# Condition weights: one gather per slot, spread through a DRAM scratch tensor, with w1 tiles no longer buffered in a ring

A Trainium2 kernel in raw Bass, reviewed for correctness before it was run.

## The reference

~~~python
import numpy as np
import jax
import jax.numpy as jnp
def _softmax(x, axis=-1):
    return jax.nn.softmax(x, axis=axis)
def _gelu(x):
    return jax.nn.gelu(x, approximate=True)
def _silu(x):
    return jax.nn.silu(x)
def _sigmoid(x):
    return jax.nn.sigmoid(x)
def _layernorm(x, axis=-1, eps=1e-05):
    m = jnp.mean(x, axis=axis, keepdims=True)
    v = jnp.var(x, axis=axis, keepdims=True)
    return (x - m) / jnp.sqrt(v + eps)
def _scatter_add(tgt, idx, src, axis=0):
    return tgt.at[idx].add(src)
def _segment_sum(src, seg, n):
    return jax.ops.segment_sum(src, seg, n)
kernel_name = 'mk_cond_resid_d2_seqx_r8_4d8286'
def setup_inputs(seed: int=0):
    np.random.seed(seed)
    _w = jnp.asarray
    def _rec_inputs():
        import jax
        import jax.numpy as jnp
        _rk = jax.random.key(seed)
        x = -0.000125 + 0.9999 * jax.random.normal(jax.random.fold_in(_rk, 1), (64, 32, 512), jnp.float32)
        _lenS = 32 - jax.random.randint(jax.random.fold_in(_rk, 7), (64,), 0, max(1, 32 // 4) + 1, jnp.int32)
        _lenS2 = 32 - jax.random.randint(jax.random.fold_in(_rk, 8), (64,), 0, max(1, 32 // 4) + 1, jnp.int32)
        itok_B_3_7 = jax.random.randint(jax.random.fold_in(_rk, 11), (64,), 3, 8, jnp.int32)
        itok_B_0_15 = jax.random.randint(jax.random.fold_in(_rk, 12), (64,), 0, 16, jnp.int32)
        return (x, itok_B_3_7, itok_B_0_15)
    x, itok_B_3_7, itok_B_0_15 = _rec_inputs()
    def _L0_cond_setup():
        import jax, jax.numpy as jnp
        import numpy as np
        MAX_LORAS, OUT, IN = (8, 512, 512)
        B, S = (4, 256)
        key = jax.random.key(seed)
        k1, k2, k3 = jax.random.split(key, 3)
        x = jax.random.normal(k1, (B, S, IN), dtype=jnp.float32)
        weight = jax.random.normal(k2, (MAX_LORAS, OUT, IN), dtype=jnp.float32) * 0.02
        adapter_ids = jax.random.randint(k3, (B,), 0, MAX_LORAS, dtype=jnp.int32)
        return {'x': x, 'weight': weight, 'adapter_ids': adapter_ids}
    _L0_cond_all = _L0_cond_setup()
    _L0_cond_in = {k: v for k, v in _L0_cond_all.items() if k in ('weight',)}
    del _L0_cond_all
    def _L1_cond_setup():
        import jax, jax.numpy as jnp
        import numpy as np
        B, C, T = (64, 32, 512)
        S, D = (16, 32)
        key = jax.random.key(seed)
        k1, k2, k3 = jax.random.split(key, 3)
        x = jax.random.normal(k1, (B, C, T), dtype=jnp.float32)
        condition = jax.random.randint(k2, (B,), 0, S, dtype=jnp.int64)
        bound = float(np.sqrt(6.0 / C))
        weights = jax.random.uniform(k3, (S, C, D), dtype=jnp.float32, minval=-bound, maxval=bound)
        return {'x': x, 'condition': condition, 'weights': weights}
    _L1_cond_all = _L1_cond_setup()
    _L1_cond_in = {k: v for k, v in _L1_cond_all.items() if k in ('weights',)}
    del _L1_cond_all
    return {'x': x, 'itok_B_3_7': itok_B_3_7, 'itok_B_0_15': itok_B_0_15, 'L0_cond_weight': _L0_cond_in['weight'], 'L1_cond_weights': _L1_cond_in['weights']}
def reference(x, itok_B_3_7, itok_B_0_15, L0_cond_weight, L1_cond_weights):
    import jax
    import jax.numpy as jnp
    def _L0_cond_ref(x, weight, adapter_ids):
        import jax, jax.numpy as jnp
        import numpy as np
        MAX_LORAS, OUT, IN = (8, 512, 512)
        B, S = (4, 256)
        w = weight[adapter_ids]
        return jnp.einsum('bsi,boi->bso', x, w)
    def _L1_cond_ref(x, condition, weights):
        import jax, jax.numpy as jnp
        import numpy as np
        B, C, T = (64, 32, 512)
        S, D = (16, 32)
        W = weights[condition]
        return jnp.einsum('bct,bcd->bdt', x, W)
    x = x + _L0_cond_ref(x, L0_cond_weight, itok_B_3_7)
    x = x + _L1_cond_ref(x, itok_B_0_15, L1_cond_weights)
    return x
_drawn_inputs = setup_inputs
def setup_inputs(seed=0):
    import zlib
    import numpy as np
    out = dict(_drawn_inputs(seed))
    spreads = {}
    factors = {}
    for name, (base, spread) in spreads.items():
        noise = np.random.default_rng([zlib.crc32(name.encode()), seed]).standard_normal(out[name].shape)
        drawn = base * np.exp(spread * noise) if base else spread * noise
        out[name] = jnp.asarray(drawn.astype(out[name].dtype))
    for name, factor in factors.items():
        out[name] = (out[name] * factor).astype(out[name].dtype)
    return out
~~~

## The kernel before

This version passed the check below.

~~~python
from contextlib import ExitStack
import concourse.bass as bass
import numpy as np
from concourse import mybir
F32 = mybir.dt.float32
BF16 = mybir.dt.bfloat16
F32R = mybir.dt.float32r
I32 = mybir.dt.int32
U32 = mybir.dt.uint32
ALU = mybir.AluOpType
AX = mybir.AxisListType
P = 128
BATCH, CH, STEPS = 64, 32, 512
ADAPTERS, CONDS = 8, 16
ROWS = BATCH * CH
SLOTS = P // CH
CHUNKS = STEPS // P
MIN_TILES = BATCH // SLOTS
MAX_TILES = (BATCH + ADAPTERS * (SLOTS - 1)) // SLOTS
GROUP = 4
LOOPS = (MIN_TILES - GROUP) // GROUP
C_SLOT = 0
C_BEFORE = C_SLOT + MAX_TILES * SLOTS
C_XROW = C_BEFORE + BATCH
C_WROW = C_XROW + 1
C_IDENT = C_WROW + 1
C_MASK = C_IDENT + P
C_BLOCK = C_MASK + SLOTS
C_END = C_BLOCK + CH
M_USED = 0
M_N_USED = M_USED + ADAPTERS
M_N_TILES = M_N_USED + 1
M_PLACE = M_N_TILES + 1
M_END = M_PLACE + MAX_TILES
def constants():
    c = np.zeros((P, C_END), np.float32)
    row = np.arange(P)
    c[:, C_SLOT:C_BEFORE] = np.arange(MAX_TILES * SLOTS)
    c[:, C_BEFORE:C_XROW] = np.arange(BATCH) < row[:, None]
    c[:, C_XROW] = ROWS + row % CH
    c[:, C_WROW] = row % CH
    c[:, C_IDENT:C_MASK] = np.eye(P)
    c[:, C_MASK:C_BLOCK] = row[:, None] // CH == np.arange(SLOTS)
    c[:, C_BLOCK:C_END] = row[:, None] % CH == np.arange(CH)
    return c
def build(nc, x, ids, w0, w1, const, out):
    with ExitStack() as ctx:
        def sb(name, shape, dt=F32):
            return ctx.enter_context(nc.sbuf_tensor(name, shape, dt))
        def sem(name):
            return ctx.enter_context(nc.semaphore(name))
        w_raw = sb("w_raw", [P, GROUP, CHUNKS * STEPS])
        w_hi = sb("w_hi", [P, ADAPTERS, CHUNKS * STEPS], F32R)
        w_lo = sb("w_lo", [P, ADAPTERS, CHUNKS * STEPS], F32R)
        x_tile = sb("x_tile", [P, GROUP, STEPS])
        w1_rows = sb("w1_rows", [P, GROUP, CH])
        w1_eye = sb("w1_eye", [P, 2, CH])
        block = sb("block", [P, 2, P])
        u_hi = sb("u_hi", [P, 2, CHUNKS * P], F32R)
        u_lo = sb("u_lo", [P, 2, CHUNKS * P], F32R)
        z_tile = sb("z_tile", [P, 2, STEPS])
        cst = sb("cst", [P, C_END])
        idt = sb("idt", [BATCH, 2 + BATCH], I32)
        ones = sb("ones", [BATCH, P], BF16)
        ones_row = sb("ones_row", [P, ADAPTERS])
        onehot = sb("onehot", [BATCH, ADAPTERS], BF16)
        below = sb("below", [BATCH, ADAPTERS])
        same_before = sb("same_before", [BATCH, BATCH])
        rank = sb("rank", [BATCH, 1])
        batch_at = sb("batch_at", [BATCH, SLOTS, P], BF16)
        cond_at = sb("cond_at", [BATCH, SLOTS, P], BF16)
        tiles = sb("tiles", [P, ADAPTERS], I32)
        tiles_end = sb("tiles_end", [1, ADAPTERS])
        present = sb("present", [1, ADAPTERS])
        places_end = sb("places_end", [1, ADAPTERS])
        named = sb("named", [1, ADAPTERS])
        at_place = sb("at_place", [1, ADAPTERS, ADAPTERS])
        base_terms = sb("base_terms", [BATCH, ADAPTERS])
        base = sb("base", [BATCH, 1])
        in_slot = sb("in_slot", [BATCH, MAX_TILES * SLOTS], BF16)
        x_index = sb("x_index", [P, MAX_TILES], U32)
        w1_index = sb("w1_index", [P, MAX_TILES], U32)
        last_tile = sb("last_tile", [1, 1])
        tile_no = sb("tile_no", [1, MAX_TILES])
        ended = sb("ended", [1, MAX_TILES, ADAPTERS])
        meta = sb("meta", [1, M_END], I32)
        counts_ps = ctx.enter_context(nc.psum_tensor("counts_ps", [P, ADAPTERS], F32))
        batch_ps = ctx.enter_context(nc.psum_tensor("batch_ps", [P, MAX_TILES], F32))
        cond_ps = ctx.enter_context(nc.psum_tensor("cond_ps", [P, MAX_TILES], F32))
        u_ps = [ctx.enter_context(nc.psum_tensor(f"u_ps{i}", [P, CHUNKS * P], F32)) for i in range(2)]
        z_ps = [ctx.enter_context(nc.psum_tensor(f"z_ps{i}", [P, STEPS], F32)) for i in range(2)]
        tables_landed = sem("tables_landed")
        rest_landed = sem("rest_landed")
        chunk_landed = [sem(f"chunk_landed{i}") for i in range(CHUNKS)]
        raw_landed = [sem(f"raw_landed{i}") for i in range(GROUP)]
        x_landed = [sem(f"x_landed{i}") for i in range(GROUP)]
        w1_landed = [sem(f"w1_landed{i}") for i in range(GROUP)]
        rows_asked = sem("rows_asked")
        rows_zeroed = sem("rows_zeroed")
        table_step = sem("table_step")
        onehot_ready = sem("onehot_ready")
        counts_ready = sem("counts_ready")
        in_slot_ready = sem("in_slot_ready")
        batch_ready = sem("batch_ready")
        cond_ready = sem("cond_ready")
        zeroed = sem("zeroed")
        cond_zeroed = sem("cond_zeroed")
        batch_at_ready = sem("batch_at_ready")
        cond_at_ready = sem("cond_at_ready")
        used_ready = sem("used_ready")
        index_ready = sem("index_ready")
        meta_ready = sem("meta_ready")
        eye_added = sem("eye_added")
        w_hi_ready = sem("w_hi_ready")
        w_split = sem("w_split")
        w1_eye_ready = sem("w1_eye_ready")
        block_ready = sem("block_ready")
        u_ready = sem("u_ready")
        u_hi_ready = sem("u_hi_ready")
        u_split = sem("u_split")
        z_ready = sem("z_ready")
        z_copied = sem("z_copied")
        z_stored = [sem(f"z_stored{i}") for i in range(2)]
        def const_of(start, width, rows=P):
            return cst[0:rows, start:start + width]
        def entry(eng, at, largest, least=0):
            return eng.value_load(meta[0:1, at:at + 1] if isinstance(at, int) else meta[0:1, bass.ds(at, 1)],
                                  min_val=least, max_val=largest)
        def split_count(k):
            return CHUNKS + k
        def hi_count(k, h):
            return CHUNKS + 2 * (k - 1) + h + 1
        def half_of(h):
            return slice(h * CHUNKS // 2 * STEPS, (h + 1) * CHUNKS // 2 * STEPS)
        def weight(parts, k, h):
            return parts[:, k, half_of(h)]
        def weight_after(g, r):
            return r + 1 if isinstance(g, int) else GROUP + r + 1
        def slot_rows(at):
            rows = at[:].rearrange("b j (i c) -> b (j i) c", c=CH)
            return rows[:, 0:SLOTS * SLOTS:SLOTS + 1, :]
        def known(g, r, least):
            return not isinstance(g, int) or GROUP * g + r >= least
        def pair_uses(g, r):
            return 2 * g + r // 2
        prog = ctx.enter_context(nc.Block())
        @prog.sync
        def _(sp):
            sp.dma_start(cst[:, 0:C_IDENT], const[:, 0:C_IDENT]).then_inc(tables_landed, 16)
            sp.dma_start(idt[:], ids).then_inc(tables_landed, 16)
            sp.dma_start(cst[:, C_IDENT:C_END], const[:, C_IDENT:C_END]).then_inc(rest_landed, 16)
            sp.wait_ge(used_ready, 1)
            which = entry(sp, M_USED, ADAPTERS - 1)
            for c in range(CHUNKS):
                sp.dma_start(w_raw[:, 0, c * STEPS:(c + 1) * STEPS],
                             w0[bass.ds(which, 1), :, c * STEPS:(c + 1) * STEPS].rearrange("a p n -> p (a n)")
                             ).then_inc(chunk_landed[c], 16)
            sp.wait_ge(meta_ready, 1)
            n_used = entry(sp, M_N_USED, ADAPTERS, 1)
            def load_from(k):
                with sp.If(n_used > k):
                    if k >= GROUP:
                        sp.wait_ge(w_split, split_count(k - GROUP))
                    sp.wait_ge(rows_asked, 2 if k == 1 else k + 2)
                    which = entry(sp, M_USED + k, ADAPTERS - 1)
                    sp.dma_start(w_raw[:, k % GROUP, :],
                                 w0[bass.ds(which, 1)].rearrange("a p n -> p (a n)")
                                 ).then_inc(raw_landed[k % GROUP], 16)
                    if k + 1 < ADAPTERS:
                        load_from(k + 1)
            load_from(1)
        @prog.gpsimd
        def _(pool):
            nc.gpsimd.memset(batch_at[:], 0.0).then_inc(zeroed, 1)
            nc.gpsimd.memset(ones[:], 1.0)
            pool.wait_ge(zeroed, 1)
            nc.gpsimd.iota(slot_rows(batch_at), pattern=[[0, SLOTS], [0, CH]], base=-BATCH,
                           channel_multiplier=1,
                           allow_small_or_imprecise_dtypes=True).then_inc(batch_at_ready, 1)
            nc.gpsimd.memset(x_tile[:], 0.0).then_inc(rows_zeroed, 1)
            pool.wait_ge(rows_zeroed, 1)
            def gather_x(t):
                if t >= GROUP:
                    pool.wait_ge(u_ready, t - GROUP + 1)
                nc.gpsimd.indirect_dma_start(
                    x_tile[:, t % GROUP, :], None, x,
                    bass.IndirectOffsetOnAxis(ap=x_index[:, t:t + 1], axis=0),
                    bounds_check=ROWS - 1, oob_is_err=False,
                    engine_sem=rows_asked).then_inc(x_landed[t % GROUP], 16)
            def gather_w1(t):
                if t >= GROUP:
                    pool.wait_ge(w1_eye_ready, t - GROUP + 1)
                nc.gpsimd.indirect_dma_start(
                    w1_rows[:, t % GROUP, :], None, w1,
                    bass.IndirectOffsetOnAxis(ap=w1_index[:, t:t + 1], axis=0),
                    bounds_check=CONDS * CH - 1, oob_is_err=False).then_inc(w1_landed[t % GROUP], 16)
            def scatter(t):
                pool.wait_ge(z_copied, t + 1)
                nc.gpsimd.indirect_dma_start(
                    out, bass.IndirectOffsetOnAxis(ap=x_index[:, t:t + 1], axis=0),
                    z_tile[:, t % 2, :], None,
                    bounds_check=ROWS - 1, oob_is_err=False).then_inc(z_stored[t % 2], 16)
            def step(t):
                gather_x(t + GROUP)
                gather_w1(t + GROUP)
                if t >= 1:
                    scatter(t - 1)
            def from_tile(t):
                def finish():
                    for last in range(t - 1, t + GROUP):
                        scatter(last)
                    for parity in range(2):
                        pool.wait_ge(z_stored[parity], 16 * ((t + GROUP + 1 - parity) // 2))
                if t + GROUP == MAX_TILES:
                    finish()
                    return
                with pool.If(n_tiles > t + GROUP):
                    step(t)
                    from_tile(t + 1)
                with pool.Else():
                    finish()
            pool.wait_ge(index_ready, 1)
            gather_x(0)
            pool.wait_ge(index_ready, 2)
            gather_w1(0)
            for t in range(1, GROUP):
                gather_x(t)
                gather_w1(t)
            for t in range(MIN_TILES - GROUP):
                step(t)
            pool.wait_ge(meta_ready, 1)
            n_tiles = entry(pool, M_N_TILES, MAX_TILES, MIN_TILES)
            from_tile(MIN_TILES - GROUP)
        @prog.scalar
        def _(act):
            act.wait_ge(cond_zeroed, 1)
            act.wait_ge(tables_landed, 32)
            nc.scalar.copy(slot_rows(cond_at),
                           idt[:, 1:2].unsqueeze(2).broadcast_to([BATCH, SLOTS, CH])).then_inc(cond_at_ready, 1)
            def weight_hi(k):
                act.wait_ge(eye_added, split_count(k))
                for h in range(2):
                    nc.scalar.copy(weight(w_hi, k, h), w_raw[:, k % GROUP, half_of(h)]).then_inc(w_hi_ready, 1)
            def u_high(g, r):
                act.wait_ge(u_ready, GROUP * g + r + 1)
                nc.scalar.copy(u_hi[:, r % 2, :], u_ps[r % 2][:]).then_inc(u_hi_ready, 1)
            def z_out(g, r):
                act.wait_ge(z_ready, GROUP * g + r + 1)
                if known(g, r, 2):
                    act.wait_ge(z_stored[r % 2], 16 * pair_uses(g, r))
                nc.scalar.copy(z_tile[:, r % 2, :], z_ps[r % 2][:]).then_inc(z_copied, 1)
            def step(g, r, weights=True):
                if known(g, r, 1):
                    z_out(g, r - 1)
                u_high(g, r + 1)
                if weights:
                    with act.If(n_used > GROUP * g + r + 1):
                        weight_hi(weight_after(g, r))
            def from_tile(t):
                def finish():
                    z_out(0, t - 1)
                    z_out(0, t)
                if t + 1 == MAX_TILES:
                    finish()
                    return
                with act.If(n_tiles > t + 1):
                    step(0, t, weights=False)
                    from_tile(t + 1)
                with act.Else():
                    finish()
            for c in range(CHUNKS):
                act.wait_ge(eye_added, c + 1)
                at = slice(c * STEPS, (c + 1) * STEPS)
                nc.scalar.copy(w_hi[:, 0, at], w_raw[:, 0, at]).then_inc(w_hi_ready, 1)
            u_high(0, 0)
            act.wait_ge(meta_ready, 1)
            n_used = entry(act, M_N_USED, ADAPTERS, 1)
            n_tiles = entry(act, M_N_TILES, MAX_TILES, MIN_TILES)
            for r in range(GROUP):
                step(0, r)
            with act.Fori(1, LOOPS) as g:
                for r in range(GROUP):
                    step(g, r, weights=GROUP + r + 1 < ADAPTERS)
            for t in range(GROUP * LOOPS, MIN_TILES - 1):
                step(0, t, weights=False)
            from_tile(MIN_TILES - 1)
        @prog.vector
        def _(dve):
            marked = [0]
            def mark(ins):
                marked[0] += 1
                ins.then_inc(table_step, 1)
                return marked[0]
            def after(step):
                dve.wait_ge(table_step, step)
            v = nc.vector
            v.memset(cond_at[:], 0.0).then_inc(cond_zeroed, 1)
            ones_set = mark(v.memset(ones_row[:], 1.0))
            dve.wait_ge(tables_landed, 32)
            adapter_no = const_of(C_SLOT, ADAPTERS, BATCH)
            v.tensor_scalar(onehot[:], adapter_no, idt[:, 0:1], None, ALU.is_equal).then_inc(onehot_ready, 1)
            mark(v.tensor_scalar(below[:], adapter_no, idt[:, 0:1], None, ALU.is_lt))
            ranked = mark(v.scalar_tensor_tensor(same_before[:], idt[:, 2:2 + BATCH], idt[:, 0:1],
                                                 const_of(C_BEFORE, BATCH, BATCH), ALU.is_equal, ALU.mult,
                                                 accum_out=rank[:]))
            dve.wait_ge(counts_ready, 1)
            tiled = mark(v.tensor_scalar(tiles[:], counts_ps[:], 1.0 / SLOTS, 0.5 - 0.5 / SLOTS,
                                         ALU.mult, ALU.add))
            seen = mark(v.tensor_scalar(present[:], counts_ps[0:1, :], 0.0, None, ALU.is_gt))
            after(tiled)
            based = mark(v.scalar_tensor_tensor(base_terms[:], tiles[0:BATCH, :], float(SLOTS), below[:],
                                                ALU.mult, ALU.mult, accum_out=base[:]))
            after(seen)
            placed = mark(v.tensor_tensor_scan(places_end[:], ones_row[0:1, :], present[:], 0.0,
                                               ALU.mult, ALU.add))
            after(based)
            v.tensor_scalar(in_slot[:], const_of(C_SLOT, MAX_TILES * SLOTS, BATCH), rank[:], base[:],
                            ALU.subtract, ALU.is_equal).then_inc(in_slot_ready, 1)
            naming = mark(v.tensor_tensor(named[:], present[:], const_of(C_SLOT, ADAPTERS, 1), ALU.mult))
            sq = [1, ADAPTERS, ADAPTERS]
            after(placed)
            matched = mark(v.tensor_tensor(at_place[:],
                                           const_of(C_SLOT + 1, ADAPTERS, 1).unsqueeze(2).broadcast_to(sq),
                                           places_end[:].unsqueeze(1).broadcast_to(sq), ALU.is_equal))
            tiled_to = mark(v.tensor_tensor_scan(tiles_end[:], ones_row[0:1, :], tiles[0:1, :], 0.0,
                                                 ALU.mult, ALU.add))
            after(matched)
            matched = mark(v.tensor_tensor(at_place[:], at_place[:],
                                           named[:].unsqueeze(1).broadcast_to(sq), ALU.mult))
            dve.wait_ge(batch_ready, 1)
            v.tensor_scalar(x_index[:], batch_ps[:], float(CH), const_of(C_XROW, 1), ALU.mult,
                            ALU.add).then_inc(index_ready, 1)
            after(matched)
            with nc.allow_low_precision(reason="small whole numbers"):
                v.tensor_reduce(meta[:, M_USED:M_USED + ADAPTERS], at_place[:], AX.X,
                                ALU.add).then_inc(used_ready, 1)
            dve.wait_ge(cond_ready, 1)
            v.tensor_scalar(w1_index[:], cond_ps[:], float(CH), const_of(C_WROW, 1), ALU.mult,
                            ALU.add).then_inc(index_ready, 1)
            after(tiled_to)
            lasting = mark(v.tensor_scalar(last_tile[:], tiles_end[:, ADAPTERS - 1:ADAPTERS], -1.0, None,
                                           ALU.add))
            mark(v.tensor_copy(meta[:, M_N_TILES:M_N_TILES + 1], tiles_end[:, ADAPTERS - 1:ADAPTERS]))
            mark(v.tensor_copy(meta[:, M_N_USED:M_N_USED + 1], places_end[:, ADAPTERS - 1:ADAPTERS]))
            after(lasting)
            after(mark(v.tensor_scalar(tile_no[:], const_of(C_SLOT, MAX_TILES, 1), last_tile[:], None, ALU.min)))
            wide = [1, MAX_TILES, ADAPTERS]
            after(mark(v.tensor_tensor(ended[:], tiles_end[:].unsqueeze(1).broadcast_to(wide),
                                       tile_no[:].unsqueeze(2).broadcast_to(wide), ALU.is_le)))
            after(mark(v.tensor_tensor(ended[:], ended[:], present[:].unsqueeze(1).broadcast_to(wide),
                                       ALU.mult)))
            with nc.allow_low_precision(reason="small whole numbers"):
                v.tensor_reduce(meta[:, M_PLACE:M_PLACE + MAX_TILES], ended[:], AX.X,
                                ALU.add).then_inc(meta_ready, 1)
            def diag_blocks(buf, chunks):
                blocks = w_raw[:, buf, :].rearrange("p (m c) -> p m c", c=P)
                return blocks[:, chunks.start * (CHUNKS + 1):(chunks.stop - 1) * (CHUNKS + 1) + 1:CHUNKS + 1, :]
            def add_eye(buf, chunks=range(CHUNKS)):
                diag = diag_blocks(buf, chunks)
                v.tensor_tensor(diag, diag, const_of(C_IDENT, P).unsqueeze(1).broadcast_to([P, len(chunks), P]),
                                ALU.add).then_inc(eye_added, 1)
            def weight_eye(k):
                uses = k // GROUP if k % GROUP == 0 else k // GROUP + 1
                dve.wait_ge(raw_landed[k % GROUP], 16 * uses)
                add_eye(k % GROUP)
            def weight_lo(k):
                for h in range(2):
                    dve.wait_ge(w_hi_ready, hi_count(k, h))
                    last = v.tensor_tensor(weight(w_lo, k, h), w_raw[:, k % GROUP, half_of(h)],
                                           weight(w_hi, k, h).bitcast(F32), ALU.subtract)
                last.then_inc(w_split, 1)
            def chunk_lo(c):
                dve.wait_ge(w_hi_ready, c + 1)
                at = slice(c * STEPS, (c + 1) * STEPS)
                v.tensor_tensor(w_lo[:, 0, at], w_raw[:, 0, at], w_hi[:, 0, at].bitcast(F32),
                                ALU.subtract).then_inc(w_split, 1)
            def diagonal(g, r):
                t, buf = GROUP * g + r, r % GROUP
                dve.wait_ge(w1_landed[buf], 16 * (g + r // GROUP + 1))
                v.tensor_tensor(w1_eye[:, r % 2, :], w1_rows[:, buf, :], const_of(C_BLOCK, CH),
                                ALU.add).then_inc(w1_eye_ready, 1)
                dve.wait_ge(w1_eye_ready, t + 1)
                if known(g, r, 2):
                    dve.wait_ge(u_ready, t - 1)
                shape = [P, SLOTS, CH]
                v.tensor_tensor(block[:, r % 2, :].rearrange("p (j d) -> p j d", d=CH),
                                w1_eye[:, r % 2, :].unsqueeze(1).broadcast_to(shape),
                                const_of(C_MASK, SLOTS).unsqueeze(2).broadcast_to(shape),
                                ALU.mult).then_inc(block_ready, 1)
            def u_low(g, r):
                t = GROUP * g + r
                dve.wait_ge(u_hi_ready, t + 1)
                if known(g, r, 2):
                    dve.wait_ge(z_ready, t - 1)
                v.tensor_tensor(u_lo[:, r % 2, :], u_ps[r % 2][:], u_hi[:, r % 2, :].bitcast(F32),
                                ALU.subtract).then_inc(u_split, 1)
            def step(g, r, lo=True, eye=True):
                diagonal(g, r + 2)
                u_low(g, r + 1)
                if lo:
                    with dve.If(n_used > GROUP * g + r + 1):
                        weight_lo(weight_after(g, r))
                        if eye:
                            with dve.If(n_used > GROUP * g + r + 2):
                                weight_eye(weight_after(g, r) + 1)
            def from_tile(t):
                if t + 2 == MAX_TILES:
                    u_low(0, t + 1)
                    return
                with dve.If(n_tiles > t + 2):
                    step(0, t, lo=False)
                    from_tile(t + 1)
                with dve.Else():
                    u_low(0, t + 1)
            dve.wait_ge(rest_landed, 16)
            for c in range(CHUNKS):
                dve.wait_ge(chunk_landed[c], 16)
                add_eye(0, range(c, c + 1))
                if c == CHUNKS - 2:
                    diagonal(0, 0)
                if c >= 1:
                    chunk_lo(c - 1)
            chunk_lo(CHUNKS - 1)
            diagonal(0, 1)
            u_low(0, 0)
            dve.wait_ge(meta_ready, 1)
            n_used = entry(dve, M_N_USED, ADAPTERS, 1)
            n_tiles = entry(dve, M_N_TILES, MAX_TILES, MIN_TILES)
            with dve.If(n_used > 1):
                weight_eye(1)
            for r in range(GROUP):
                step(0, r)
            with dve.Fori(1, LOOPS) as g:
                for r in range(GROUP):
                    step(g, r, lo=GROUP + r + 1 < ADAPTERS, eye=GROUP + r + 2 < ADAPTERS)
            for t in range(GROUP * LOOPS, MIN_TILES - 2):
                step(0, t, lo=False)
            from_tile(MIN_TILES - 2)
        @prog.tensor
        def _(pe):
            pe.wait_ge(batch_at_ready, 1)
            pe.wait_ge(onehot_ready, 1)
            nc.tensor.matmul(counts_ps[:], ones[:], onehot[:]).then_inc(counts_ready, 1)
            pe.wait_ge(in_slot_ready, 1)
            slot_of = in_slot[:].rearrange("b (t j) -> b j t", j=SLOTS)
            for j in range(SLOTS):
                last = nc.tensor.matmul(batch_ps[:], batch_at[:, j, :], slot_of[:, j, :],
                                        start=(j == 0), stop=(j == SLOTS - 1))
            last.then_inc(batch_ready, 1)
            pe.wait_ge(cond_at_ready, 1)
            for j in range(SLOTS):
                last = nc.tensor.matmul(cond_ps[:], cond_at[:, j, :], slot_of[:, j, :],
                                        start=(j == 0), stop=(j == SLOTS - 1))
            last.then_inc(cond_ready, 1)
            def stage1(g, r):
                t, buf = GROUP * g + r, r % GROUP
                pe.wait_ge(x_landed[buf], 16 * (g + r // GROUP + 1))
                pe.wait_ge(block_ready, t + 1)
                if known(g, r, 2):
                    pe.wait_ge(u_split, t - 1)
                for c in range(CHUNKS):
                    last = nc.tensor.matmul(u_ps[r % 2][:, c * P:(c + 1) * P],
                                            x_tile[:, buf, c * P:(c + 1) * P], block[:, r % 2, :])
                last.then_inc(u_ready, 1)
            def stage2(g, r):
                t = GROUP * g + r
                first = isinstance(g, int) and t == 0
                if not first:
                    place = entry(pe, M_PLACE + t, ADAPTERS - 1)
                pe.wait_ge(u_split, t + 1)
                if not first:
                    pe.wait_ge(w_split, place + CHUNKS)
                if known(g, r, 2):
                    pe.wait_ge(z_copied, t - 1)
                for c in range(CHUNKS):
                    if first:
                        pe.wait_ge(w_split, c + 1)
                    for n, (u, w) in enumerate(((u_hi, w_hi), (u_hi, w_lo), (u_lo, w_hi))):
                        at = slice(c * STEPS, (c + 1) * STEPS)
                        last = nc.tensor.matmul(z_ps[r % 2][:], u[:, r % 2, c * P:(c + 1) * P],
                                                w[:, 0, at] if first else w[:, bass.ds(place, 1), at],
                                                start=(c == 0 and n == 0), stop=(c == CHUNKS - 1 and n == 2))
                last.then_inc(z_ready, 1)
            def step(g, r):
                stage1(g, r + 1)
                stage2(g, r)
            def from_tile(t):
                if t + 1 == MAX_TILES:
                    stage2(0, t)
                    return
                with pe.If(n_tiles > t + 1):
                    step(0, t)
                    from_tile(t + 1)
                with pe.Else():
                    stage2(0, t)
            stage1(0, 0)
            stage1(0, 1)
            stage2(0, 0)
            pe.wait_ge(meta_ready, 1)
            n_tiles = entry(pe, M_N_TILES, MAX_TILES, MIN_TILES)
            for r in range(1, GROUP):
                step(0, r)
            with pe.Fori(1, LOOPS) as g:
                for r in range(GROUP):
                    step(g, r)
            for t in range(GROUP * LOOPS, MIN_TILES - 1):
                step(0, t)
            from_tile(MIN_TILES - 1)
def kernel(x, itok_B_3_7, itok_B_0_15, L0_cond_weight, L1_cond_weights):
    import concourse.bacc as bacc
    from concourse.bass_utils import run_bass_kernel_spmd
    x = np.ascontiguousarray(x)
    id0, id1 = np.asarray(itok_B_3_7), np.asarray(itok_B_0_15)
    ids = np.concatenate([id0[:, None], id1[:, None], np.broadcast_to(id0[None, :], (BATCH, BATCH))], axis=1)
    w0 = np.asarray(L0_cond_weight).transpose(0, 2, 1).reshape(ADAPTERS, CHUNKS, P, STEPS).transpose(0, 2, 1, 3)
    arrays = {
        "x": x.reshape(ROWS, STEPS),
        "ids": np.ascontiguousarray(ids),
        "w0": np.ascontiguousarray(w0).reshape(ADAPTERS, P, CHUNKS * STEPS),
        "w1": np.ascontiguousarray(np.asarray(L1_cond_weights).reshape(CONDS * CH, CH)),
        "const": constants(),
    }
    nc = bacc.Bacc("TRN2", target_bir_lowering=False, num_devices=1)
    args = {n: nc.dram_tensor(n, a.shape, mybir.dt.from_np(a.dtype), kind="ExternalInput").ap()
            for n, a in arrays.items()}
    out = nc.dram_tensor("out", (ROWS, STEPS), F32, kind="ExternalOutput").ap()
    build(nc, out=out, **args)
    done = run_bass_kernel_spmd(nc, [arrays], core_ids=[0])
    return done.results[0]["out"].reshape(BATCH, CH, STEPS)
~~~

## The change

The change takes most of the condition-weight gathers off the GPSIMD queue. Only the first four tiles still gather their `w1` rows one tile at a time. For all later tiles, one indirect DMA fetches a whole 32x32 matrix per slot into `w1_slots`, and SP writes that to a DRAM scratch and reads it back in `(j c) t d` order into `w1_rows`. A single vector add then forms every remaining `w1_eye`, and the tile loop picks its slice by register offset.

~~~diff
--- before.py
+++ after.py
@@ -42,9 +42,9 @@
     c[:, C_IDENT:C_MASK] = np.eye(P)
     c[:, C_MASK:C_BLOCK] = row[:, None] // CH == np.arange(SLOTS)
     c[:, C_BLOCK:C_END] = row[:, None] % CH == np.arange(CH)
     return c
-def build(nc, x, ids, w0, w1, const, out):
+def build(nc, x, ids, w0, w1, const, w1_scratch, out):
     with ExitStack() as ctx:
         def sb(name, shape, dt=F32):
             return ctx.enter_context(nc.sbuf_tensor(name, shape, dt))
         def sem(name):
@@ -52,14 +52,15 @@
         w_raw = sb("w_raw", [P, GROUP, CHUNKS * STEPS])
         w_hi = sb("w_hi", [P, ADAPTERS, CHUNKS * STEPS], F32R)
         w_lo = sb("w_lo", [P, ADAPTERS, CHUNKS * STEPS], F32R)
         x_tile = sb("x_tile", [P, GROUP, STEPS])
-        w1_rows = sb("w1_rows", [P, GROUP, CH])
-        w1_eye = sb("w1_eye", [P, 2, CH])
         block = sb("block", [P, 2, P])
         u_hi = sb("u_hi", [P, 2, CHUNKS * P], F32R)
         u_lo = sb("u_lo", [P, 2, CHUNKS * P], F32R)
         z_tile = sb("z_tile", [P, 2, STEPS])
+        w1_rows = sb("w1_rows", [P, MAX_TILES, CH])
+        w1_eye = sb("w1_eye", [P, MAX_TILES, CH])
+        w1_slots = sb("w1_slots", [MAX_TILES * SLOTS, CH * CH])
         cst = sb("cst", [P, C_END])
         idt = sb("idt", [BATCH, 2 + BATCH], I32)
         ones = sb("ones", [BATCH, P], BF16)
         ones_row = sb("ones_row", [P, ADAPTERS])
@@ -79,15 +80,17 @@
         base = sb("base", [BATCH, 1])
         in_slot = sb("in_slot", [BATCH, MAX_TILES * SLOTS], BF16)
         x_index = sb("x_index", [P, MAX_TILES], U32)
         w1_index = sb("w1_index", [P, MAX_TILES], U32)
+        slot_cond = sb("slot_cond", [MAX_TILES * SLOTS, 1], U32)
         last_tile = sb("last_tile", [1, 1])
         tile_no = sb("tile_no", [1, MAX_TILES])
         ended = sb("ended", [1, MAX_TILES, ADAPTERS])
         meta = sb("meta", [1, M_END], I32)
         counts_ps = ctx.enter_context(nc.psum_tensor("counts_ps", [P, ADAPTERS], F32))
         batch_ps = ctx.enter_context(nc.psum_tensor("batch_ps", [P, MAX_TILES], F32))
         cond_ps = ctx.enter_context(nc.psum_tensor("cond_ps", [P, MAX_TILES], F32))
+        slot_cond_ps = ctx.enter_context(nc.psum_tensor("slot_cond_ps", [MAX_TILES * SLOTS, 1], F32))
         u_ps = [ctx.enter_context(nc.psum_tensor(f"u_ps{i}", [P, CHUNKS * P], F32)) for i in range(2)]
         z_ps = [ctx.enter_context(nc.psum_tensor(f"z_ps{i}", [P, STEPS], F32)) for i in range(2)]
         tables_landed = sem("tables_landed")
         rest_landed = sem("rest_landed")
@@ -95,15 +98,19 @@
         raw_landed = [sem(f"raw_landed{i}") for i in range(GROUP)]
         x_landed = [sem(f"x_landed{i}") for i in range(GROUP)]
         w1_landed = [sem(f"w1_landed{i}") for i in range(GROUP)]
         rows_asked = sem("rows_asked")
+        w1_slots_landed = sem("w1_slots_landed")
+        w1_spread = sem("w1_spread")
+        w1_rest_landed = sem("w1_rest_landed")
         rows_zeroed = sem("rows_zeroed")
         table_step = sem("table_step")
         onehot_ready = sem("onehot_ready")
         counts_ready = sem("counts_ready")
         in_slot_ready = sem("in_slot_ready")
         batch_ready = sem("batch_ready")
         cond_ready = sem("cond_ready")
+        slot_cond_ready = sem("slot_cond_ready")
         zeroed = sem("zeroed")
         cond_zeroed = sem("cond_zeroed")
         batch_at_ready = sem("batch_at_ready")
         cond_at_ready = sem("cond_at_ready")
@@ -156,8 +163,15 @@
                              w0[bass.ds(which, 1), :, c * STEPS:(c + 1) * STEPS].rearrange("a p n -> p (a n)")
                              ).then_inc(chunk_landed[c], 16)
             sp.wait_ge(meta_ready, 1)
             n_used = entry(sp, M_N_USED, ADAPTERS, 1)
+            def spread_w1():
+                sp.wait_ge(w1_slots_landed, 16)
+                sp.dma_start(w1_scratch, w1_slots[:]).then_inc(w1_spread, 16)
+                sp.wait_ge(w1_spread, 16)
+                sp.dma_start(w1_rows[:, GROUP:, :],
+                             w1_scratch.rearrange("(t j) (c d) -> (j c) t d", j=SLOTS, d=CH)[:, GROUP:, :]
+                             ).then_inc(w1_rest_landed, 16)
             def load_from(k):
                 with sp.If(n_used > k):
                     if k >= GROUP:
                         sp.wait_ge(w_split, split_count(k - GROUP))
@@ -165,10 +179,15 @@
                     which = entry(sp, M_USED + k, ADAPTERS - 1)
                     sp.dma_start(w_raw[:, k % GROUP, :],
                                  w0[bass.ds(which, 1)].rearrange("a p n -> p (a n)")
                                  ).then_inc(raw_landed[k % GROUP], 16)
+                    if k == 1:
+                        spread_w1()
                     if k + 1 < ADAPTERS:
                         load_from(k + 1)
+                if k == 1:
+                    with sp.Else():
+                        spread_w1()
             load_from(1)
         @prog.gpsimd
         def _(pool):
             nc.gpsimd.memset(batch_at[:], 0.0).then_inc(zeroed, 1)
@@ -187,23 +206,20 @@
                     bass.IndirectOffsetOnAxis(ap=x_index[:, t:t + 1], axis=0),
                     bounds_check=ROWS - 1, oob_is_err=False,
                     engine_sem=rows_asked).then_inc(x_landed[t % GROUP], 16)
             def gather_w1(t):
-                if t >= GROUP:
-                    pool.wait_ge(w1_eye_ready, t - GROUP + 1)
                 nc.gpsimd.indirect_dma_start(
-                    w1_rows[:, t % GROUP, :], None, w1,
+                    w1_rows[:, t, :], None, w1,
                     bass.IndirectOffsetOnAxis(ap=w1_index[:, t:t + 1], axis=0),
-                    bounds_check=CONDS * CH - 1, oob_is_err=False).then_inc(w1_landed[t % GROUP], 16)
+                    bounds_check=CONDS * CH - 1, oob_is_err=False).then_inc(w1_landed[t], 16)
             def scatter(t):
                 pool.wait_ge(z_copied, t + 1)
                 nc.gpsimd.indirect_dma_start(
                     out, bass.IndirectOffsetOnAxis(ap=x_index[:, t:t + 1], axis=0),
                     z_tile[:, t % 2, :], None,
                     bounds_check=ROWS - 1, oob_is_err=False).then_inc(z_stored[t % 2], 16)
             def step(t):
                 gather_x(t + GROUP)
-                gather_w1(t + GROUP)
                 if t >= 1:
                     scatter(t - 1)
             def from_tile(t):
                 def finish():
@@ -219,14 +235,21 @@
                     from_tile(t + 1)
                 with pool.Else():
                     finish()
             pool.wait_ge(index_ready, 1)
+            gather_w1(0)
+            pool.wait_ge(index_ready, 2)
             gather_x(0)
-            pool.wait_ge(index_ready, 2)
-            gather_w1(0)
-            for t in range(1, GROUP):
+            gather_w1(1)
+            gather_x(1)
+            pool.wait_ge(slot_cond_ready, 1)
+            nc.gpsimd.indirect_dma_start(
+                w1_slots[:], None, w1.rearrange("(s c) d -> s (c d)", c=CH),
+                bass.IndirectOffsetOnAxis(ap=slot_cond[:], axis=0),
+                bounds_check=CONDS - 1, oob_is_err=False).then_inc(w1_slots_landed, 16)
+            for t in range(2, GROUP):
+                gather_w1(t)
                 gather_x(t)
-                gather_w1(t)
             for t in range(MIN_TILES - GROUP):
                 step(t)
             pool.wait_ge(meta_ready, 1)
             n_tiles = entry(pool, M_N_TILES, MAX_TILES, MIN_TILES)
@@ -326,18 +349,19 @@
                                                  ALU.mult, ALU.add))
             after(matched)
             matched = mark(v.tensor_tensor(at_place[:], at_place[:],
                                            named[:].unsqueeze(1).broadcast_to(sq), ALU.mult))
-            dve.wait_ge(batch_ready, 1)
-            v.tensor_scalar(x_index[:], batch_ps[:], float(CH), const_of(C_XROW, 1), ALU.mult,
+            dve.wait_ge(cond_ready, 1)
+            v.tensor_scalar(w1_index[:], cond_ps[:], float(CH), const_of(C_WROW, 1), ALU.mult,
                             ALU.add).then_inc(index_ready, 1)
             after(matched)
             with nc.allow_low_precision(reason="small whole numbers"):
                 v.tensor_reduce(meta[:, M_USED:M_USED + ADAPTERS], at_place[:], AX.X,
                                 ALU.add).then_inc(used_ready, 1)
-            dve.wait_ge(cond_ready, 1)
-            v.tensor_scalar(w1_index[:], cond_ps[:], float(CH), const_of(C_WROW, 1), ALU.mult,
+            dve.wait_ge(batch_ready, 1)
+            v.tensor_scalar(x_index[:], batch_ps[:], float(CH), const_of(C_XROW, 1), ALU.mult,
                             ALU.add).then_inc(index_ready, 1)
+            v.tensor_copy(slot_cond[:], slot_cond_ps[:]).then_inc(slot_cond_ready, 1)
             after(tiled_to)
             lasting = mark(v.tensor_scalar(last_tile[:], tiles_end[:, ADAPTERS - 1:ADAPTERS], -1.0, None,
                                            ALU.add))
             mark(v.tensor_copy(meta[:, M_N_TILES:M_N_TILES + 1], tiles_end[:, ADAPTERS - 1:ADAPTERS]))
@@ -374,20 +398,31 @@
                 at = slice(c * STEPS, (c + 1) * STEPS)
                 v.tensor_tensor(w_lo[:, 0, at], w_raw[:, 0, at], w_hi[:, 0, at].bitcast(F32),
                                 ALU.subtract).then_inc(w_split, 1)
             def diagonal(g, r):
-                t, buf = GROUP * g + r, r % GROUP
-                dve.wait_ge(w1_landed[buf], 16 * (g + r // GROUP + 1))
-                v.tensor_tensor(w1_eye[:, r % 2, :], w1_rows[:, buf, :], const_of(C_BLOCK, CH),
-                                ALU.add).then_inc(w1_eye_ready, 1)
-                dve.wait_ge(w1_eye_ready, t + 1)
+                t = GROUP * g + r
+                if known(g, r, GROUP):
+                    eye = w1_eye[:, t, :] if isinstance(t, int) else w1_eye[:, bass.ds(t, 1), :].squeeze(1)
+                else:
+                    dve.wait_ge(w1_landed[t], 16)
+                    v.tensor_tensor(w1_eye[:, t, :], w1_rows[:, t, :], const_of(C_BLOCK, CH),
+                                    ALU.add).then_inc(w1_eye_ready, 1)
+                    dve.wait_ge(w1_eye_ready, t + 1)
+                    eye = w1_eye[:, t, :]
                 if known(g, r, 2):
                     dve.wait_ge(u_ready, t - 1)
                 shape = [P, SLOTS, CH]
                 v.tensor_tensor(block[:, r % 2, :].rearrange("p (j d) -> p j d", d=CH),
-                                w1_eye[:, r % 2, :].unsqueeze(1).broadcast_to(shape),
+                                eye.unsqueeze(1).broadcast_to(shape),
                                 const_of(C_MASK, SLOTS).unsqueeze(2).broadcast_to(shape),
                                 ALU.mult).then_inc(block_ready, 1)
+            def other_eyes():
+                n = MAX_TILES - GROUP
+                dve.wait_ge(w1_rest_landed, 16)
+                v.tensor_tensor(w1_eye[:, GROUP:, :], w1_rows[:, GROUP:, :],
+                                const_of(C_BLOCK, CH).unsqueeze(1).broadcast_to([P, n, CH]),
+                                ALU.add).then_inc(w1_eye_ready, 1)
+                dve.wait_ge(w1_eye_ready, GROUP + 1)
             def u_low(g, r):
                 t = GROUP * g + r
                 dve.wait_ge(u_hi_ready, t + 1)
                 if known(g, r, 2):
@@ -428,8 +463,10 @@
             n_tiles = entry(dve, M_N_TILES, MAX_TILES, MIN_TILES)
             with dve.If(n_used > 1):
                 weight_eye(1)
             for r in range(GROUP):
+                if r + 2 == GROUP:
+                    other_eyes()
                 step(0, r)
             with dve.Fori(1, LOOPS) as g:
                 for r in range(GROUP):
                     step(g, r, lo=GROUP + r + 1 < ADAPTERS, eye=GROUP + r + 2 < ADAPTERS)
@@ -442,17 +479,17 @@
             pe.wait_ge(onehot_ready, 1)
             nc.tensor.matmul(counts_ps[:], ones[:], onehot[:]).then_inc(counts_ready, 1)
             pe.wait_ge(in_slot_ready, 1)
             slot_of = in_slot[:].rearrange("b (t j) -> b j t", j=SLOTS)
-            for j in range(SLOTS):
-                last = nc.tensor.matmul(batch_ps[:], batch_at[:, j, :], slot_of[:, j, :],
-                                        start=(j == 0), stop=(j == SLOTS - 1))
-            last.then_inc(batch_ready, 1)
+            def in_rows(out, values, ready):
+                for j in range(SLOTS):
+                    last = nc.tensor.matmul(out[:], values[:, j, :], slot_of[:, j, :],
+                                            start=(j == 0), stop=(j == SLOTS - 1))
+                last.then_inc(ready, 1)
             pe.wait_ge(cond_at_ready, 1)
-            for j in range(SLOTS):
-                last = nc.tensor.matmul(cond_ps[:], cond_at[:, j, :], slot_of[:, j, :],
-                                        start=(j == 0), stop=(j == SLOTS - 1))
-            last.then_inc(cond_ready, 1)
+            in_rows(cond_ps, cond_at, cond_ready)
+            nc.tensor.matmul(slot_cond_ps[:], in_slot[:], cond_at[:, 0, 0:1])
+            in_rows(batch_ps, batch_at, batch_ready)
             def stage1(g, r):
                 t, buf = GROUP * g + r, r % GROUP
                 pe.wait_ge(x_landed[buf], 16 * (g + r // GROUP + 1))
                 pe.wait_ge(block_ready, t + 1)
@@ -523,7 +560,8 @@
     nc = bacc.Bacc("TRN2", target_bir_lowering=False, num_devices=1)
     args = {n: nc.dram_tensor(n, a.shape, mybir.dt.from_np(a.dtype), kind="ExternalInput").ap()
             for n, a in arrays.items()}
     out = nc.dram_tensor("out", (ROWS, STEPS), F32, kind="ExternalOutput").ap()
-    build(nc, out=out, **args)
+    w1_scratch = nc.dram_tensor("w1_scratch", (MAX_TILES * SLOTS, CH * CH), F32, kind="Internal").ap()
+    build(nc, w1_scratch=w1_scratch, out=out, **args)
     done = run_bass_kernel_spmd(nc, [arrays], core_ids=[0])
     return done.results[0]["out"].reshape(BATCH, CH, STEPS)
~~~

## The check

The check is the build for the chip, then a run in the instruction-level simulator with its race detector on. The run must end, and the outputs must be finite and agree with the reference within bounds. The ways it can end:

A. it passes
B. a data race: two accesses to the same memory (SBUF, PSUM or DRAM) that nothing orders, a PSUM bank conflict among them
C. a semaphore race: a wait that different increments can meet, or an increment or clear that is not ordered with a wait and can change what the wait sees
D. deadlock or hang: instructions wait on each other for ever, whether the build finds the cycle, the simulator stops, or the run times out
E. NaN or inf turns up in an output or on the way
F. wrong values: finite, but they differ from the reference by more than the check allows
G. a read of memory that was never written or still holds another tile's data, or an access out of bounds
H. the build refuses the kernel: no space, an operand or instruction that the hardware rules do not allow, or a check of the builder such as low-precision accumulation
I. the chip stops the program with an error

## The review, before the run

**Slot conditions.** `in_slot` is [64, 88], with column t*4+j. `cond_at[:, 0, 0:1]` holds the raw condition, because `slot_rows` fills block (0,0). The new matmul therefore gives [88, 1]: the condition of each slot, and 0 for an empty slot. Values up to 15 are exact in bf16. PE has already waited for `in_slot_ready` and `cond_at_ready`. The matmul has no increment of its own. DVE copies after `batch_ready`, which a later PE matmul raises, and `u_ps` already relies on PE order in this way.

**PSUM.** There are four small tensors, two `u_ps` and two `z_ps`. At one bank each this is exactly the eight banks the Trainium skill's PSUM page gives. DVE reads `cond_ps` while PE writes `slot_cond_ps` and `batch_ps`, which are in other banks. The old kernel overlapped its `batch_ps` read with `cond_ps` writes in the same way.

**SBUF.** The large buffers take 181 KiB, the three w1 buffers 9.5 KiB, and `cst` with the small tables about 6 KiB. That is about 196.3 KiB, under the roughly 208 KiB usable on the skill's SBUF page.

**Index order.** `index_ready` 1 now means `w1_index` and 2 means `x_index`. Pool gathers w1(0) after 1 and x(0) after 2. `slot_cond_ready` guards the slot gather. Every index is at most 15, against `bounds_check=CONDS - 1`, so all 88 rows are written.

**Scratch path.** The write waits for `w1_slots_landed` 16, and the read waits for `w1_spread` 16. That is the completion wait the skill's DMA page requires between a write and a dependent read. In the rearrange, j has stride 1024 and c has stride 32 with count 32, so `(j c)` merges to stride 32, count 128; t has stride 4096. Partition j*32+c of tile t receives w1[cond*32+c], the same as `w1_index`. Source and destination are both [128, 18, 32]. The destination `w1_rows[:, GROUP:, :]` is disjoint from gathered tiles 0..3.

**Semaphores.** Each `w1_landed[t]` gets 16 once and is waited at 16 once. `w1_eye_ready` rises to 4 from tiles 0..3 and to 5 from `other_eyes`, which waits for 5. `other_eyes` runs before `step(0, 2)`, whose `diagonal(0, 4)` is the first reader of the bulk part. Removing Pool's `w1_eye_ready` wait is sound because no `w1_rows` or `w1_eye` slot is reused. `block` is still guarded by `u_ready` t-1.

**Dynamic slice.** In the loop g is 1 or 2 and r reaches 5, so t runs 6..13. The static tail reaches at most 21 of 22. The parity `r % 2` still matches t.

**Deadlock.** SP issues load 1 after two x gathers, then waits for the slot gather. That gather needs only `slot_cond_ready` and earlier unblocked Pool work. Load 2 needs `gather_x(3)`, which is unblocked. Loads 3 and 4 need `u_ready` 1 and 2, from tiles 0 and 1, which use the per-tile gathers. The rest-load is issued before load 2, so `other_eyes` waits on nothing that needs tile 4. With one adapter, the `Else` runs the same `spread_w1()`, so exactly one copy executes.

**Rows and scatter.** `gather_x` still waits for `u_ready`, `rows_asked` counts only x gathers, and the scatter waits are untouched.

**Numerics.** The same additions and products are made on the same values.

**Least trusted.** The builder-facing forms are the weakest point: `w1_eye[:, bass.ds(t, 1), :].squeeze(1)` on a DVE operand, the indirect gather from the reshaped `w1` view (a row step of 32 instead of 1024 would give wrong values), and an `Else` after an `If` that holds nested `If`s without one. Register-offset slices already feed the matmuls, nested `If`/`Else` is used on Pool, and the [16, 1024] view is contiguous from offset 0. No line contradicts any of the three forms.

A 86%, B 3%, C 1%, D 2%, E 0.5%, F 2.5%, G 1%, H 3.5%, I 0.5%.

Forecast: A.

## The result

The version passed the check.

## Which parts matter

Each of these was run through the same check:

- the change without its part at lines 191 to 228 (from `if t >= GROUP:`) of the kernel before: failed with a data race ("RaceCondition: Single-core race (core 0) / READ(x_index) without proper synchronization with prior op WRITE(x_index) which is DVE instruction #17, but this READ is only synchronized with DVE instructions through #15. / Prior Instruction I-962 : DVE TensorScalarPtr wait:S[batch_ready]>=1 out=[dt.uint32@x_index_set:[[22, 128], [1, 22]]] in=[dt.float32@batch_ps_set:[[22, 128], [1, 22]], 32, dt.float32@cst_set+152:[[318, 128], [1, 1]]] op0=AluOpType.mult reverse0=False op1=AluOpType.add reverse1=False apply_transpose=False is_tensor_scalar_addr=False is_scal")

## Why

The evidence is one passing run of the whole change and one run with a part left out. The rest is arithmetic on the printed code.

**Index order.** DVE now writes `w1_index` first and `x_index` second, each raising `index_ready` by 1. Pool matches this: `pool.wait_ge(index_ready, 1)` stands before `gather_w1(0)`, and `pool.wait_ge(index_ready, 2)` before `gather_x(0)`. A count of 1 therefore proves only the condition index.

The run without the Pool part decides this place. There the old Pool code waits for 1 and then calls `gather_x(0)`, which reads `x_index`. The tool reports the read "only synchronized with DVE instructions through #15" against a write at #17. Counting the vector calls from `v.memset(cond_at[:], 0.0)` as 1 puts the write of `w1_index` at 15, the reduce into `meta` at 16 and the write of `x_index` at 17. The printed `wait:S[batch_ready]>=1` and the output `x_index_set` agree.

**Slot conditions.** The single matmul into `slot_cond_ps` raises no semaphore. It stands before `in_rows(batch_ps, batch_at, batch_ready)` on PE. DVE has waited for `batch_ready` before `v.tensor_copy(slot_cond[:], slot_cond_ps[:])`. The Trainium skill's page on TensorE says matmuls finish in program order. With the matmul placed after the batch matmuls, `batch_ready` would no longer cover it (not run).

**Scratch.** Three waits form the chain: `w1_slots_landed` before the write, `w1_spread` before the read and `w1_rest_landed` before the add. The skill's DMA page says that sharing a queue does not order a write with a dependent read. Without the `w1_spread` wait the read back would be unordered (not run). The view `"(t j) (c d) -> (j c) t d"` sends slot j, channel c to partition 32j + c, which is the layout the single gathers give. Every slot index lies in 0..15, so all 88 rows of `w1_slots` are written, empty slots included.

**Counts of `w1_eye_ready`.** Tiles 0 to 3 raise it to 4 and `other_eyes` raises it to 5, which it waits for. The `other_eyes` call comes after `diagonal(0, 3)` and before `diagonal(0, 4)`. Called at r = 0, it would find the count at 2, raise it to 3 and wait for 5, while the missing increments stood later on the same engine (not run).

**Progress.** SP waits for the slot gather between weight loads 1 and 2. Pool reaches that gather after two x gathers, and the wait that stands directly before it is on `slot_cond_ready`, which DVE raises before `meta_ready`. With `n_used` at 1, the `Else` runs `spread_w1()`; without it `other_eyes` would wait for ever (not run).

**Reuse.** `w1_rows` and `w1_eye` have a slice for each of 22 tiles, so dropping Pool's wait on `w1_eye_ready` leaves no slot to protect.

**Not settled.** The part left out is large, and it also removes the slot gather, so its race says nothing about the later waits; the tool reported the race first. The adapters lie in 3..7, so at most five are used and at most (64 + 15) // 4 = 19 tiles occur. The tail for tiles 19 to 21 is not exercised by such inputs, and the one-adapter `Else` runs only if all 64 ids agree. Nothing shown tests them.

## On a chip

No chip run is shown, so neither the time gained nor the trip through DRAM has been observed there. The write and the read back of `w1_scratch` rest on the wait for the full `w1_spread` count, which the skill's DMA page gives as the ordering a kernel has. The read back moves runs of 32 fp32 values, 128 bytes, below the 512 bytes that page names for line rate; that concerns speed, not values.

## The review in hindsight

The forecast was right. The step that the left-out run confirms is "`index_ready` 1 now means `w1_index` and 2 means `x_index`", followed by the check that Pool gathers in that order. The run with the old Pool code fails at that pairing.

The other deciding steps were the count of `w1_eye_ready` to 4 and then 5, the strides of the scratch view worked out to partition j*32+c, and the walk showing that the rest-load `other_eyes` waits for needs nothing of tile 4. The SBUF sum also holds when recounted: 181 KiB, 9.5 KiB and about 6 KiB.

The place given the least trust, the builder-facing forms, was accepted: the build took the register slice with `squeeze(1)`, the reshaped `w1` view and the `Else`. The review argued these from similar forms elsewhere, which was reasonable but not proof. It did not notice that ids of 3..7 keep some of the checked branches, such as the last three tiles, out of the run. That does not alter the forecast.

## What to carry to other kernels

When a change swaps the order in which a producer raises one shared counting semaphore, recheck which value each consumer waits for; the left-out run shows that an old wait can then race. For data that goes out to DRAM and back, look for a wait on the write's full completion count before the read is issued, since the skill's DMA page says a shared queue does not order them. When a ring becomes one slot per tile, confirm that each dropped wait protected only reuse.
